# A change to a kernel

A Trainium2 kernel in raw Bass. Each change is traced through the code before it is run; then its result is given, and at the end why.

## The inputs

From the reference program:

~~~python
kernel_name = 'mk_adj_ffn_d2_adj_r2_1c24be'
~~~

The reference program's inputs, by name, type and shape:

~~~text
x: float32 [4096, 128]
adj: float32 [4096, 4096]
L0_gnn_W_in1: float32 [128, 256]
L0_gnn_b_in1: float32 [256]
L0_gnn_W_out1: float32 [256, 256]
L0_gnn_b_out1: float32 [256]
L0_gnn_W_self1: float32 [128, 256]
L0_gnn_b_self1: float32 [256]
L0_gnn_g1: float32 [256]
L0_gnn_be1: float32 [256]
L0_gnn_W_in2: float32 [256, 128]
L0_gnn_b_in2: float32 [128]
L0_gnn_W_out2: float32 [128, 128]
L0_gnn_b_out2: float32 [128]
L0_gnn_W_self2: float32 [256, 128]
L0_gnn_b_self2: float32 [128]
L0_gnn_g2: float32 [128]
L0_gnn_be2: float32 [128]
L0_ffn_gate_w: float32 [128, 8]
L0_ffn_gate_b: float32 [8]
L0_ffn_w1: float32 [8, 128, 512]
L0_ffn_b1: float32 [8, 512]
L0_ffn_w2: float32 [8, 512, 128]
L0_ffn_b2: float32 [8, 128]
L1_gnn_W: float32 [128]
L1_ffn_route_id: int32 [64]
L1_ffn_Wi: float32 [256, 128]
L1_ffn_bi: float32 [256]
L1_ffn_Wr: float32 [2, 16, 256, 256]
L1_ffn_br: float32 [2, 16, 256]
L1_ffn_Ws: float32 [2, 1, 256, 256]
L1_ffn_bs: float32 [2, 1, 256]
L1_ffn_Wo: float32 [128, 256]
L1_ffn_bo: float32 [128]
~~~

## The kernel

This version passes the check below. Parts that the changes do not touch are left out, as marked.

~~~python
from contextlib import ExitStack
import concourse.bass as bass
from concourse import mybir
F32 = mybir.dt.float32
BF16 = mybir.dt.bfloat16
I8 = mybir.dt.int8
I32 = mybir.dt.int32
U32 = mybir.dt.uint32
ALU = mybir.AluOpType
ACT = mybir.ActivationFunctionType
AX = mybir.AxisListType
ds = bass.ds
P = 128
N = 4096
D = 128
DH = 256
NT = N // P
BT = 4
BW = BT * P
NB = N // BW
# ... lines 21 to 24 left out
E1 = 8
# ... lines 26 to 40 left out
SB = BW // SEG
KH = DH // P
L2 = 2
SH = SB // 2
# ... lines 45 to 54 left out
INF = float("inf")
BIG = 1.0e4
NOWHERE = 1.0e6
CW = 2048
NC = HALF // CW
def build(nc, A, out):
    ctx = ExitStack()
    with ctx:
        def sb(name, shape, dt=F32):
            return ctx.enter_context(nc.sbuf_tensor(name, shape, dt))
        def pb(name, shape, dt=F32):
            return ctx.enter_context(nc.psum_tensor(name, shape, dt))
        def sem(name):
            return ctx.enter_context(nc.semaphore(name))
        thr_d = nc.dram_tensor("thr_d", [NB, BW], F32).ap()
        disp_d = nc.dram_tensor("disp_d", [E1 * CAP, ROW], F32).ap()
        y_d = nc.dram_tensor("y_d", [N, D], F32).ap()
        w_d = nc.dram_tensor("w_d", [L2 * E2, P, KH * DH], F32).ap()
        ring = [[sb(f"ring{s}{h}", [P, HALF]) for h in range(2)] for s in range(2)]
        S = sb("S", [P, NT * D])
        U = sb("U", [P, NT * D])
        R = sb("R", [P, NT * D])
        ident = sb("ident", [P, P])
        ones = sb("ones", [P, P])
        onesb = sb("onesb", [P, P], BF16)
        tri = sb("tri", [P, P], BF16)
        W = sb("W", [P, 2 * DH + KH * 2 * D])
        W_io = W[:, 0:DH]
        W_s1 = W[:, DH:2 * DH]
        W_us = W[:, 2 * DH:].rearrange("p (k c) -> p k c", k=KH, c=2 * D)
        w_s = W[:, 0:L2 * KH * DH]
        b_us = sb("b_us", [P, 2 * D])
        gb1 = sb("gb1", [P, 2 * KH])
        wgate = sb("wgate", [P, E1])
        rb = sb("rb", [P, NT])
        ne = sb("ne", [P, NT])
        neg_half = sb("neg_half", [P, 8])
        flags = sb("flags", [1, NB], I32)
        small = sb("small", [P, 96])
        sumc, rs_, ws_, rw_, nn = [small[:, 4 * i:4 * i + 4] for i in range(5)]
        ms, nm = [small[:, 64 + 4 * i:68 + 4 * i] for i in range(2)]
        rbp = [small[:, 72 + 4 * i:76 + 4 * i] for i in range(2)]
        smax, cdiff, bad1 = [small[:, 28 + i:29 + i] for i in range(3)]
        bad = small[:, 31:32].bitcast(BF16)[:, 0:1]
        ve = small[:, 32:40]
        rstd = small[:, 40:48]
        csum = [small[:, 48 + 8 * i:48 + 8 * i + 2 * NC] for i in range(2)]
        st6 = sb("st6", [P, 8 * 6])
        mv = sb("mv", [P, 8 * 2])
        WORK = 24 * 256 + 88
        work = sb("work", [P, WORK])
        def part(at, n):
            return work[:, at:at + n]
        pA, thr, aT = [part(BW * i, BW) for i in range(3)]
        hT = [part(BW * i, BW) for i in (3, 4)]
        own = part(5 * BW, BW)
        z1 = part(6 * BW, BT * DH)
        h1T = part(8 * BW, KH * BW)
        junk = part(10 * BW, CW // 4).bitcast(I8)
        turned_sums = part(11 * BW, BW)
        p2T, xb, o2, hnT, msk = [part(BW * i, BW) for i in range(5)]
        thr2 = [part(BW * (5 + i), BW) for i in range(2)]
        rows = part(7 * BW, BT * ROW)
        at = 7 * BW + BT * ROW
        g2, be2 = part(at, D), part(at + D, D)
        at += 2 * D
        lg, ex, sc, cw, w8, ends, gbc, shift = [part(at + 32 * i, 32) for i in range(8)]
        at += 256
        lmax, esum, slot_f, tok, over, limit = [part(at + 4 * i, 4) for i in range(6)]
        at += 24
        off, placed, gsum = [part(at + E1 * i, E1) for i in range(3)]
        at += 3 * E1
        idx = part(at, BT).bitcast(U32)
        at += 4
        oh = part(at, 16).bitcast(BF16)
        at += 16
        rb4 = part(at, 4)
        at += 4
        gate_rows = part(at, E1 * D)
        at += E1 * D
# ... lines 135 to 141 stand in the diff
        early = 7 * BW - (F1 + FK * D + D + FK)
        assert early >= at + F1 + FK * D and early >= 4 * BW
        e_w1 = [part(early, F1), part(at, F1)]
        e_w2 = [part(early + F1, FK * D), part(at + F1, FK * D)]
        at = 7 * BW
        e_b2 = [part(early + F1 + FK * D, D), part(at, D)]
        e_b1 = [part(early + F1 + FK * D + D, FK), part(at + D, FK)]
        at += D + FK
        e_idx = [part(at + 8 * i, CT).bitcast(U32) for i in range(2)]
        at += 16
        e_xT = U[:, 0:CAP]
        e_hm = U[:, CAP:(1 + FK) * CAP]
        e_y = [R[:, CAP * i:CAP * (i + 1)] for i in range(2)]
        e_lim, e_sub = [R[:, CAP * (2 + i):CAP * (3 + i)] for i in range(2)]
        e_odd = R[:, CAP * 4:CAP * 5].bitcast(I32)
        e_tags = [R[:, CAP * 5 + 2 * CT * i:CAP * 5 + 2 * CT * (i + 1)].rearrange("p (t c) -> p t c", t=CT, c=2) for i in range(2)]
        w_i = part(at, DH)
        at += DH
        w_o = part(at, KH * D)
        at += KH * D
        b_o = part(at, D)
        at += D
        b_i = part(at, KH)
        b_r = part(at + KH, L2 * KH * E2)
        at += KH + L2 * KH * E2
        b_s = part(at, L2 * KH)
        w_g = part(at + L2 * KH, 1)
        at += L2 * KH + 1
        route_sb = part(at, N // SEG)[0:1].bitcast(I32)
        assert at + N // SEG <= WORK
        F2_INPUTS = [(w_i, "WiT"), (w_o, "WoT"), (b_o, "bo_bc"), (b_i, "bi"), (b_r, "br"), (b_s, "bs"),
                     (w_g, "gnn_W"), (route_sb[:, :], "route")]
        oT, x3_even, hn3, hT3, ob = [part(BW * i, BW) for i in range(5)]
        x3_odd = part(at + N // SEG, BW)
        assert at + N // SEG + BW <= WORK
        def x3_of(k):
            return (x3_even, x3_odd)[k % 2]
        h_b = part(5 * BW, KH * BW)
        h_a = U[:, 0:KH * BW]
        wst = [ring[0][1][:, KH * DH * i:KH * DH * (i + 1)] for i in range(L2 * SB)]
        SLICE = 4
        NS = L2 * E2 // SLICE
        def slice_of(i):
            l, c = i // (NS // L2), i % (NS // L2)
            return ring[0][l][:, c * SLICE * KH * DH:(c + 1) * SLICE * KH * DH].rearrange("p (e n) -> p e n", e=SLICE, n=KH * DH)
        STORED = ((), (), (0,), (1,), (2, 3), (4,), (5, 6), (7,))
        HC = D // 2
        NQ = NT // 2
        QP = NQ // 4
        SW = BW // 2
        tf = [ring[0][0][:, NQ * HC * i:NQ * HC * (i + 1)] for i in range(4)]
        T1, T2, T3, T4n = [v.rearrange("p (q c) -> p q c", q=NQ, c=HC) for v in tf]
        def form_buffer(v):
            return v.rearrange("p (q c) -> p q c", q=QP, c=SW)
        at = 4 * NQ * HC
        S1 = [form_buffer(ring[0][0][:, at + QP * SW * i:at + QP * SW * (i + 1)]) for i in range(2)]
        at += 2 * QP * SW
        S2 = [form_buffer(ring[0][0][:, at + QP * SW * i:at + QP * SW * (i + 1)]) for i in range(2)]
        at = KH * BW + 2 * BW
        S4 = [form_buffer(U[:, at + QP * SW * i:at + QP * SW * (i + 1)]) for i in range(2)]
        Eh = W[:, 0:SW]
        Fh = W[:, SW:2 * SW]
        Fx = W[:, 2 * SW:3 * SW]
        Ex = W[:, 3 * SW:4 * SW]
        def parts(qq):
            v = ring[1][qq // 2][:, qq % 2 * QUART:(qq % 2 + 1) * QUART].rearrange("p (q j i c) -> p q j i c", q=QP, j=2, i=2, c=SW)
            return v[:, :, 0, 0, :], v[:, :, 1, 0, :], v[:, :, 0, 1, :], v[:, :, 1, 1, :]
        rows_of = S.rearrange("p (q j d c) -> p q j d c", q=NQ, j=2, d=2, c=HC)
        B11, B12, B21, B22 = rows_of[:, :, 0, 0, :], rows_of[:, :, 0, 1, :], rows_of[:, :, 1, 0, :], rows_of[:, :, 1, 1, :]
        SPLIT = range(1, NB)
        def quarters_done(b, qq):
            return 3 + (b - 1) * 4 + qq + 1
        def group_rows(g, m):
            at = m * BW + g * SH % SB * SEG
            return (h_b, h_a)[g * SH // SB][:, at:at + SH * SEG]
        HW = BW // 2
        H2 = BT // 2
        def turned(k, g, pair, m):
            if k == NB:
                return (T, PA)[g % 2][m][:, pair * P:(pair + 1) * P]
# ... lines 222 to 227 left out
        def tiles(ap, n=BT, w=D):
            return ap.rearrange("p (t d) -> p t d", t=n, d=w)
# ... lines 230 to 319 left out
        s_gate_part = sem("s_gate_part")
        s_gate_sum = sem("s_gate_sum")
        s_gsum = sem("s_gsum")
        s_l2 = sem("s_l2")
# ... lines 324 to 396 left out
        def alone(eng):
            eng.sem_inc(ticks[eng], 1)
# ... lines 399 to 403 left out
        def store_half(eng, h):
            n = BT // 2
            at = (NB - 1) * BT + h * n
            eng.dma_start(out_t[:, at:at + n, :], tiles(ob[:, h * n * D:(h + 1) * n * D], n)).then_inc(s_last[h], 16)
        block = ctx.enter_context(nc.Block())
        @block.sync
        def _(sp):
# ... lines 411 to 415 left out
                done = s_ring[slot_of(0)][n // 2] if n % 2 else s_half[n // 2]
                sp.dma_start(ring[slot_of(0)][n // 4][:, n % 4 * wide:(n % 4 + 1) * wide],
                             adjc[ds(blk(0), 1), :, n * wide:(n + 1) * wide].rearrange("o p n -> (o p) n")).then_inc(done, 16)
            load_x(0)
            load_x(1)
            for n in range(XC):
                load_eighth(n)
                if n + 2 < XC:
                    load_x(n + 2)
            for dst, name in WEIGHTS:
                sp.dma_start(dst, A[name]).then_inc(s_wts, 16)
            for q in range(4):
                load_quarter(sp, adjc, blk(1), slot_of(1), q)
            def store_thr(k):
                sp.wait_ge(s_clean, k + 1)
                alone(sp)
                sp.dma_start(thr_d[blk(k):blk(k) + 1, :], thr[0:1, :]).then_inc(s_thrst, 16)
            y_rows = y_d.rearrange("(p t) d -> p (t d)", p=P)
            def empty_buffers(k, q):
                if k == 2:
                    for n in range(q * NZ // 4, (q + 1) * NZ // 4):
                        sp.dma_start(y_rows[:, n * BW:(n + 1) * BW], zeros).then_inc(s_fill, 16)
                if k == 3:
                    n = E1 * CAP // 4
                    sp.dma_start(disp_d[q * n:(q + 1) * n, :].rearrange("(p t) r -> p (t r)", p=P), fill).then_inc(s_fill, 16)
            def refill(k):
                for q in range(4):
                    load_quarter(sp, adjc, blk(k), slot_of(k), q)
                    empty_buffers(k, q)
            sp.wait_ge(s_zero, 1)
            for k in range(NB):
                store_thr(k)
                if k + 2 < NB:
                    refill(k + 2)
            sp.wait_ge(s_thrst, 16 * NB)
            def block_inputs(j, slot):
                sp.wait_ge(s_clean2, j - 1)
                alone(sp)
                sp.dma_start(thr2[slot][:, :], thr_d[ds(j, 1), :].to_broadcast([P, BW])).then_inc(s_thr2[slot], 16)
            def load_xb(j):
                sp.wait_ge(s_x1, j + 1)
                alone(sp)
                sp.dma_start(tiles(xb), x_t[:, ds(j * BT, BT), :]).then_inc(s_xb, 16)
            def tail_inputs():
                sp.wait_ge(s_u2u, 2 * NB)
                sp.wait_ge(s_own, NB)
                sp.dma_start(g2, A["g2_bc"]).then_inc(s_wts2, 16)
                sp.dma_start(be2, A["be2_bc"]).then_inc(s_wts2, 16)
                sp.dma_start(gbc, A["gate_b_bc"]).then_inc(s_wts2, 16)
                sp.dma_start(gate_rows, A["gate_rows"]).then_inc(s_gate_rows, 16)
                sp.dma_start(w_s, A["WsT"]).then_inc(s_wself, 16)
            def refill2(j, slot):
                for n, q in enumerate(ORDER2):
                    if n < 3:
                        sp.wait_ge(s_quart2, (j - 2) * 3 + n + 1)
                    else:
                        sp.wait_ge(s_agg2, j - 1)
                    alone(sp)
                    load_quarter(sp, adjc, j, slot, q)
                    if n == 1:
                        if j == 2:
                            tail_inputs()
                        load_xb(j - 2)
                block_inputs(j, slot)
            for j in range(2, NB):
                refill2(j, 1 - j % 2)
            load_xb(NB - 2)
            for n, q in enumerate(ORDER2):
                if n < 3:
                    sp.wait_ge(s_quart2, (NB - 2) * 3 + n + 1)
                else:
                    sp.wait_ge(s_agg2, NB - 1)
                load_quarter(sp, adjT, 0, 1, q)
            load_xb(NB - 1)
            def load_weights(e, par):
                sp.dma_start(e_w1[par], A["w1"][ds(e, 1)].rearrange("o p f -> (o p) f")).then_inc(s_ein[par], 16)
                sp.dma_start(e_w2[par], A["w2"][ds(e, 1)].rearrange("o p f -> (o p) f")).then_inc(s_ein[par], 16)
                sp.dma_start(e_b1[par], A["b1"][ds(e, 1)].rearrange("o p f -> (o p) f")).then_inc(s_ein[par], 16)
                sp.dma_start(e_b2[par], A["b2_bc"][ds(e, 1)].rearrange("o p f -> (o p) f")).then_inc(s_ein[par], 16)
            sp.wait_ge(s_clean2, NB)
# ... lines 496 to 502 stand in the diff
                    sp.wait_ge(s_quart2, (NB - 1) * 3 + n + 1)
                else:
                    sp.wait_ge(s_agg2, NB)
                at = q % 2 * QUART
                sp.dma_start(ring[0][q // 2][:, at:at + QUART], A["Wr"][q // 2, :, at:at + QUART]).then_inc(s_ring[0][q], 16)
            sp.wait_ge(s_sc, 16 * NT)
            def load_rows(e, par):
                sp.dma_start(tiles(e_rows[par], CT, ROW), disp_t[:, ds(e * CT, CT), :]).then_inc(s_rin[par], 16)
            load_rows(0, 0)
            load_rows(1, 1)
            load_weights(1, 1)
            for dst, name in F2_INPUTS:
                sp.dma_start(dst, A[name]).then_inc(s_wts3, 16)
            for e in range(2, E1):
                sp.wait_ge(s_xTp, e - 1)
                sp.wait_ge(s_tags, e - 1)
                alone(sp)
                load_rows(e, e % 2)
                sp.wait_ge(s_ye, e)
                alone(sp)
                load_weights(e, e % 2)
                for i in STORED[e]:
                    sp.wait_ge(s_pre, i + 1)
                    alone(sp)
                    sp.dma_start(w_d[SLICE * i:SLICE * (i + 1)].rearrange("e p n -> p e n"), slice_of(i)).then_inc(s_wkept, 16)
            for par in range(2):
                sp.wait_ge(s_sc2[par], 16 * CT * E1 // 2)
            for c, (lo, hi) in enumerate(CHUNKS):
                sp.dma_start(tiles(R[:, lo * D:hi * D], hi - lo), y_t[:, lo:hi, :]).then_inc(s_yin[c], 16)
            def load_group(k, g):
                if k > 1:
                    sp.wait_ge(s_wu, (k - 2) * (L2 * SB) + (g + 1) * SH)
                    alone(sp)
                for n in range(g * SH, (g + 1) * SH):
                    l, s = n // SB, n % SB
                    e = sp.value_load(route_sb[0:1, ds((k - 1) * SB + s, 1)], min_val=0, max_val=E2 - 1)
                    sp.dma_start(wst[n], w_d[ds(e + l * E2, 1)].rearrange("o p n -> (o p) n")).then_inc(s_wg[g], 16)
            def refill3(b, q):
                if b - 1 in SPLIT:
                    sp.wait_ge(s_quart3, quarters_done(b - 1, q))
                elif q < 3:
                    sp.wait_ge(s_quart3, q + 1)
                else:
                    sp.wait_ge(s_agg3, 1)
                alone(sp)
                load_quarter(sp, adjT, b, 1, q)
            sp.wait_ge(s_wts3, 16 * len(F2_INPUTS))
            sp.wait_ge(s_wkept, 16 * NS)
            refill3(1, 0)
            refill3(1, 1)
            load_group(1, 0)
            load_group(1, 1)
            refill3(1, 2)
            refill3(1, 3)
            load_group(1, 2)
            load_group(1, 3)
            for b in range(2, NB):
                refill3(b, 0)
                refill3(b, 1)
                load_group(b, 0)
                load_group(b, 1)
                refill3(b, 2)
                load_group(b, 2)
                load_group(b, 3)
                refill3(b, 3)
            for g in range(NG):
                load_group(NB, g)
            sp.wait_ge(s_out, NB + 1)
            alone(sp)
            store_half(sp, 0)
            sp.wait_ge(s_stored, 16 * (NB - 1))
            for h in range(2):
                sp.wait_ge(s_last[h], 16)
        @block.scalar
        def _(act):
            def check(k, q):
                slot = slot_of(k)
                if q == 0 and k >= 2:
                    act.wait_ge(s_bad, k - 1)
                    alone(act)
                if k == 0:
                    act.wait_ge(s_half[q], 16)
                act.wait_ge(s_ring[slot][q], (k // 2 + 1) * 16)
                alone(act)
                for col in range(q * NC // 2, (q + 1) * NC // 2):
                    src = ring[slot][col // NC][:, col % NC * CW:(col % NC + 1) * CW]
                    act.drain()
                    last = nc.scalar.activation(junk, src, ACT.Gelu, scale=GELU_SCALE, accum_out=csum[slot][:, col:col + 1])
                if q == 3:
                    last.then_inc(s_cnt, 1)
            def evac_hT(k):
                act.wait_ge(s_hTp, k + 1)
                nc.scalar.copy(hT[k % 2], T[0][:, :]).then_inc(s_hT, 1)
            def normalise(k):
                act.wait_ge(s_rstd, k + 1)
                alone(act)
                for t in range(BT):
                    zt = z1[:, t * DH:(t + 1) * DH]
                    last = nc.scalar.activation(zt, zt, ACT.Identity, bias=nm[:, t:t + 1], scale=rstd[:, t:t + 1])
                last.then_inc(s_z, 1)
            def relu_h1(k):
                if k == 0:
                    act.wait_ge(s_wts, 16 * len(WEIGHTS))
                act.wait_ge(s_zT, k + 1)
                for f in range(KH):
                    last = nc.scalar.activation(h1T[:, f * BW:(f + 1) * BW], T[f][:, :], ACT.Relu,
                                                bias=gb1[:, KH + f:KH + f + 1], scale=gb1[:, f:f + 1])
                last.then_inc(s_h1T, 1)
            act.wait_ge(s_const, 1)
            for q in range(4):
                check(0, q)
            evac_hT(0)
            for k in range(1, NB):
                evac_hT(k)
                check(k, 0)
                check(k, 1)
                normalise(k - 1)
                relu_h1(k - 1)
                check(k, 2)
                check(k, 3)
            normalise(NB - 1)
            relu_h1(NB - 1)
            def step2(k, slot, rnd, prev, nxt):
                if not prev:
                    return
                act.wait_ge(s_agg2, k)
# ... lines 629 to 641 stand in the diff
                    act.wait_ge(s_hn2p, 1)
                    nc.scalar.copy(hnT, T[1][:, :]).then_inc(s_hn2T, 1)
                if k == NB:
                    act.wait_ge(s_shift, 1)
                    for t in range(BT):
                        at = (NB - 1) * BW + t * D
                        last = nc.scalar.activation(rows[:, t * ROW:t * ROW + D], S[:, at:at + D], ACT.Identity,
                                                    bias=placed[:, BT + t:BT + t + 1], scale=rstd[:, t:t + 1])
                    last.then_inc(s_rows, 1)
                act.wait_ge(s_l2, k)
                nc.scalar.activation(ex, lg, ACT.Exp).then_inc(s_ex, 1)
            peeled(act, step2, lambda k: step2(k, 0, 0, True, False))
            def expert(e, par):
                act.wait_ge(s_xTp, e + 1)
                nc.scalar.copy(e_xT[:, 0:BW], T[0][:, :])
                nc.scalar.copy(e_xT[:, BW:CAP], T[1][:, 0:CAP - BW]).then_inc(s_xT, 1)
                act.wait_ge(s_ein[par], (e // 2 + 1) * 64)
                if e == E1 - 1:
                    for n, (lo, hi) in enumerate(LPARTS):
                        for f in range(FK):
                            q = n * FK + f
                            act.wait_ge(s_h1, e * (2 * FK) + q + 1)
                            nc.scalar.activation(e_hm[:, f * CAP + lo * P:f * CAP + hi * P], HB[q % 4][:, 0:(hi - lo) * P],
                                                 ACT.Relu, bias=e_b1[par][:, f:f + 1]).then_inc(s_hm, 1)
                    return
                for q in range(2 * FK):
                    f, c = q // 2, q % 2
                    act.wait_ge(s_h1, e * (2 * FK) + q + 1)
                    nc.scalar.activation(e_hm[:, f * CAP + c * CAP // 2:f * CAP + (c + 1) * CAP // 2], HB[q % 4][:, 0:CAP // 2],
                                         ACT.Relu, bias=e_b1[par][:, f:f + 1]).then_inc(s_hm, 1)
            for e in range(E1):
                expert(e, e % 2)
            act.wait_ge(s_wts3, 16 * len(F2_INPUTS))
            act.wait_ge(s_fin2, 1)
            for c, (lo, hi) in enumerate(CHUNKS):
                if c >= FIRST:
                    act.wait_ge(s_rstd3, c + 1)
                    alone(act)
                    for t in range(lo, hi):
                        last = nc.scalar.activation(S[:, t * D:(t + 1) * D], R[:, t * D:(t + 1) * D], ACT.Identity,
                                                    bias=nm3[:, t:t + 1], scale=rstd3[:, t:t + 1])
                    last.then_inc(s_hid2, 1)
            def last_inputs():
                for h in range(2):
                    act.wait_ge(s_hn3p, NB + h)
                    nc.scalar.copy(hT3[:, h * HW:(h + 1) * HW], T[h][:, h * HW:(h + 1) * HW]).then_inc(s_hT3, 1)
                for h in range(2):
                    act.wait_ge(s_h0p, NB + h)
                    for m in range(KH):
                        last = nc.scalar.activation(h_last[:, m * BW + h * HW:m * BW + (h + 1) * HW], O[h][:, m * HW:(m + 1) * HW],
                                                    ACT.Relu, bias=b_i[:, m:m + 1])
                    last.then_inc(s_h0, 1)
                for g in range(NG):
                    act.wait_ge(s_la, g + 1)
                    alone(act)
                    rows = group_rows(g, 0)
                    nc.scalar.activation(rows, rows, ACT.Relu).then_inc(s_l, 1)
            def scaled_sum(k):
                act.wait_ge(s_agg3, k)
                act.wait_ge(s_oTt, k)
                nc.scalar.activation(oT, PA[1][:, :], ACT.Copy, scale=w_g[:, 0:1]).then_inc(s_oT, 1)
            def step3(k, slot, rnd, prev, nxt):
                if not prev:
                    for s in range(SB):
                        e = act.value_load(route_sb[0:1, ds((NB - 1) * SB + s, 1)], min_val=0, max_val=E2 - 1)
                        last = nc.scalar.copy(b_last[:, :, s:s + 1], b_r.rearrange("p (lm e) -> p lm e", lm=L2 * KH, e=E2)[:, :, ds(e, 1)])
                    last.then_inc(s_bl, 1)
                    return
                if k == NB:
                    last_inputs()
                    return
                if k == 1:
                    scaled_sum(1)
                act.wait_ge(s_hn3p, k)
                nc.scalar.copy(hT3, T[1][:, :]).then_inc(s_hT3, 1)
                act.wait_ge(s_h0p, k)
                for m in range(KH):
                    last = nc.scalar.activation(h_a[:, m * BW:(m + 1) * BW], O[m][:, :], ACT.Relu, bias=b_i[:, m:m + 1])
                last.then_inc(s_h0, 1)
                for n in range(L2 * SB):
# ... lines 722 to 747 left out
        def _(pool):
# ... lines 749 to 758 left out
            def inv_sqrt(n, var, s_in, at_in, s_out, nth, ve=ve, rstd=rstd):
# ... lines 760 to 764 left out
                nc.gpsimd.tensor_tensor(rstd[:, 0:n], ve[:, 0:n], neg_half[:, 0:1].to_broadcast([P, n]), ALU.pow).then_inc(s_out, 1)
            mv8 = tiles(mv[:, :], 8, 2)
            nc.gpsimd.memset(at_last, 0.0)
            for c, (lo, hi) in enumerate(XPARTS):
                inv_sqrt(hi - lo, tiles(mv0, NT, 2)[:, lo:hi, 1], s_mv0, c + 1, s_rstd0, c + 1, ve0[:, lo:hi], rstd0[:, lo:hi])
# ... lines 770 to 781 left out
            nc.gpsimd.memset(tiles(fill, 10, ROW)[:, :, D + 1], NOWHERE).then_inc(s_zero, 1)
            def moments(k):
# ... lines 784 to 788 left out
                nc.gpsimd.tensor_tensor(rstd[:, 0:BT], ve[:, 0:BT], neg_half[:, 0:1].to_broadcast([P, BT]), ALU.pow)
                pool.drain()
                nc.gpsimd.tensor_tensor(nm, nm, rstd[:, 0:BT], ALU.mult).then_inc(s_rstd, 1)
            def own_T2(k):
# ... lines 793 to 795 left out
                nc.gpsimd.tensor_tensor(tiles(own), tiles(U[:, at]), ne[:, blk(k) * BT:(blk(k) + 1) * BT].unsqueeze(2).to_broadcast([P, BT, D]), ALU.mult)
# ... lines 797 to 808 left out
            def step2(k, slot, rnd, prev, nxt):
                if not prev:
                    return
                for nth in (2 * k - 1, 2 * k):
                    pool.wait_ge(s_mv2, nth)
                    alone(pool)
                    nc.gpsimd.tensor_tensor(rstd[:, 0:BT], ve[:, 0:BT], neg_half[:, 0:1].to_broadcast([P, BT]), ALU.pow).then_inc(s_rstd2, 1)
# ... lines 816 to 833 left out
            for c, (lo, hi) in enumerate(CHUNKS):
                pool.wait_ge(s_mv3, c + 1)
                alone(pool)
                power = nc.gpsimd.tensor_tensor(rstd3[:, lo:hi], ve3[:, lo:hi], neg_half[:, 0:1].to_broadcast([P, hi - lo]), ALU.pow)
# ... lines 838 to 844 left out
            def store_rows(k):
                pool.wait_ge(s_out, k + 1)
                alone(pool)
                nc.gpsimd.dma_start(out_t[:, ds((k - 1) * BT, BT), :], tiles(ob)).then_inc(s_stored, 16)
            def add_bias(k, normed):
                pool.wait_ge(s_hn3, normed)
                alone(pool)
                nc.gpsimd.tensor_tensor(tiles(x3_of(k)), tiles(x3_of(k)), b_o.unsqueeze(1).to_broadcast([P, BT, D]), ALU.add).then_inc(s_x3b, 1)
# ... lines 853 to 858 left out
            for h in range(2):
                some = slice(h * H2, (h + 1) * H2)
                inv_sqrt(H2, mv8[:, some, 1], s_mv4, NB + h, s_rstd4, first_power + NB + h, ve[:, some], rstd[:, some])
# ... lines 862 to 864 left out
        def _(dve):
            mv8 = tiles(mv[:, :], 8, 2)
# ... lines 867 to 886 left out
            def moments_x(c):
# ... lines 888 to 896 left out
                nc.vector.memset(tiles(S[:, lo * D:hi * D], hi - lo)[:, :, LAST:D], 1.0)
# ... lines 898 to 910 left out
            def verdict(k):
# ... lines 912 to 915 left out
                nc.vector.tensor_reduce(cdiff, csum[slot_of(k)], AX.X, ALU.add)
                dve.drain()
                nc.vector.tensor_reduce(smax, sumc, AX.X, ALU.max)
# ... lines 919 to 921 left out
                nc.vector.tensor_tensor(tiles(empties), identb.unsqueeze(1).to_broadcast([P, BT, P]), nn.unsqueeze(2).to_broadcast([P, BT, P]),
                                        ALU.mult).then_inc(s_diag, 1)
            def row_of_sums(src):
                nc.vector.transpose(fix_turn, src)
                dve.drain()
                nc.vector.tensor_reduce(pA[:, 0:16], fix_turn.rearrange("p (b j) -> p b j", b=16, j=32), AX.X, ALU.add)
# ... lines 928 to 931 left out
                nc.vector.tensor_reduce(tot, pA[0:32, 0:64].rearrange("p (r b) -> p b r", r=4, b=16), AX.X, ALU.add)
                dve.drain()
                nc.vector.tensor_copy(fix_turn[0:32, :].rearrange("p (b j) -> p b j", b=16, j=32), tot.unsqueeze(2).to_broadcast([32, 16, 32]))
# ... lines 935 to 993 left out
            def self_rows(k):
                for u in range(2):
                    dve.wait_ge(s_self, k * 2 + u + 1)
                    alone(dve)
                    some = slice(u * 2 * DH, (u + 1) * 2 * DH)
                    nc.vector.tensor_copy(z1[:, some], O[u][:, :]).then_inc(s_zpre, 1)
# ... lines 1000 to 1013 left out
            def layer2_inputs(k):
                dve.drain()
                for u in range(2):
# ... lines 1017 to 1023 left out
                    nc.vector.tensor_tensor(tiles(U[:, cols], 2), src[:, :, 0:D], b_us[:, 0:D].unsqueeze(1).to_broadcast([P, 2, D]), ALU.add)
                    nc.vector.tensor_tensor(tiles(R[:, cols], 2), src[:, :, D:2 * D], b_us[:, D:2 * D].unsqueeze(1).to_broadcast([P, 2, D]),
# ... lines 1026 to 1045 left out
            def fold_weights():
                dve.wait_ge(s_wts, 16 * len(WEIGHTS))
                alone(dve)
                for kk in range(KH):
                    nc.vector.tensor_scalar(t_in1d[:, kk * P:(kk + 1) * P], t_in1T[:, kk * P:(kk + 1) * P],
                                            t_in1T[:, kk * P + LAST:kk * P + LAST + 1], None, ALU.subtract)
                dve.drain()
                nc.vector.tensor_copy(tiles(t_in1d, KH, P)[:, :, LAST], t_bin1).then_inc(s_wprep, 1)
                nc.vector.tensor_tensor(b_us[:, D:2 * D], b_us[:, D:2 * D], t_bs2, ALU.add)
                dve.wait_ge(s_wprod, 1)
                nc.vector.tensor_copy(W_s1, SR[:, 0:DH])
                nc.vector.tensor_copy(W_io, O[0][:, 0:DH])
                nc.vector.tensor_copy(W_us[:, :, 0:D], tiles(O[1][:, 0:2 * D], KH))
                nc.vector.tensor_copy(b_us[:, 0:D], O[1][:, 2 * D:3 * D]).then_inc(s_wready, 1)
                dve.drain()
            def tail(k):
                aggregate(k)
                column_sums(k)
                verdict(k)
                mask_if_needed(k)
                empty_rows(k)
                scales(k)
                if k == 0:
                    self_rows(0)
                dve.drain()
                out_tiles(k)
                moments(k)
                layer2_inputs(k)
            fold_weights()
            for k in range(1, NB):
                tail(k - 1)
                self_rows(k)
            tail(NB - 1)
            dve.wait_ge(s_own, NB)
            dve.drain()
            def mask2(j, slot, landed):
                for q in range(4):
                    dve.wait_ge(s_ring[slot][q], landed)
                    alone(dve)
                flag = dve.value_load(flags[0:1, ds(j, 1)], min_val=0, max_val=2 * P)
                with dve.If(flag > 0):
                    mask_block(slot, thr2[slot], msk)
                dve.drain().then_inc(s_clean2, 1)
            def lnorm_stats(src):
                stats(src, BT)
                dve.drain()
                nc.vector.tensor_scalar(ve[:, 0:BT], mv8[:, 0:BT, 1], LN_EPS, None, ALU.add).then_inc(s_mv2, 1)
            def lnorm_scale(k, which):
                dve.wait_ge(s_rstd2, k * 2 - 1 + which)
                alone(dve)
            def e3(ap):
                return tiles(ap, BT, E1)
            def bce(ap):
                return ap.unsqueeze(2).to_broadcast([P, BT, E1])
            def bct(ap):
                return ap.unsqueeze(1).to_broadcast([P, BT, E1])
            rows3 = tiles(rows, BT, ROW)
            def normed_rows(x1, tiles_of):
                for t in tiles_of:
                    nc.vector.tensor_scalar(rows[:, t * ROW:t * ROW + D], x1[t], mv8[:, t, 0:1], rstd[:, t:t + 1], ALU.subtract, ALU.mult)
            def add_branch(k):
                j = k - 1
                nc.vector.tensor_copy(rb4, rb[:, ds(j * BT, BT)])
                dve.wait_ge(s_t2, k + 1)
                alone(dve)
                dve.drain()
                for t in range(BT):
                    c = slice(t * D, (t + 1) * D)
                    last = nc.vector.scalar_tensor_tensor(o2[:, c], T[0][:, c], rb4[:, t:t + 1], R[:, ds(j * BW + t * D, D)], ALU.mult, ALU.add)
                last.then_inc(s_t2u, 1)
                dve.drain()
                ot = [o2[:, t * D:(t + 1) * D] for t in range(BT)]
                lnorm_stats(lambda t: ot[t])
                for t in range(BT):
                    nc.vector.scalar_tensor_tensor(ot[t], ot[t], mv8[:, t, 0:1], g2, ALU.subtract, ALU.mult)
                dve.drain()
                lnorm_scale(k, 0)
                for t in range(BT):
                    nc.vector.scalar_tensor_tensor(ot[t], ot[t], rstd[:, t:t + 1], be2, ALU.mult, ALU.add)
                dve.drain()
                dve.wait_ge(s_xb, k * 16)
                alone(dve)
# ... lines 1128 to 1145 stand in the diff
                    dve.wait_ge(s_sc, (k - 1) * (16 * BT))
# ... lines 1147 to 1156 stand in the diff
                    nc.vector.tensor_scalar(placed[:, 0:BT], mv8[:, 0:BT, 0], -1.0, None, ALU.mult)
                dve.drain()
                lnorm_scale(k, 1)
                nc.vector.tensor_tensor(e3(shift), e3(shift), bce(rstd[:, 0:BT]), ALU.mult)
# ... lines 1161 to 1173 stand in the diff
                    dve.wait_ge(s_lg, 1)
                    alone(dve)
                    nc.vector.tensor_tensor(e3(lg), e3(SR[:, 0:BT * E1]), bce(rstd[:, 0:BT]), ALU.mult)
                if k < NB:
                    nc.vector.tensor_scalar(tok, tok, float(BW), None, ALU.add)
                dve.drain()
                nc.vector.tensor_tensor(lg, lg, shift, ALU.add)
                dve.drain()
                nc.vector.tensor_reduce(lmax, e3(lg), AX.X, ALU.max)
                dve.drain()
                nc.vector.tensor_tensor(e3(sc), e3(lg), bce(lmax), ALU.is_equal)
                dve.drain()
                nc.vector.tensor_tensor(sc, sc, w8, ALU.mult)
                nc.vector.tensor_tensor(e3(lg), e3(lg), bce(lmax), ALU.subtract).then_inc(s_l2, 1)
                dve.drain()
                nc.vector.tensor_reduce(over, e3(sc), AX.X, ALU.max)
                dve.drain()
                nc.vector.tensor_tensor(e3(oh), e3(sc), bce(over), ALU.is_equal).then_inc(s_oh, 1)
                dve.drain()
                nc.vector.tensor_tensor(cw, ends, oh, ALU.mult)
                dve.wait_ge(s_ex, k)
                alone(dve)
                nc.vector.tensor_reduce(esum, e3(ex), AX.X, ALU.add)
                dve.drain()
                nc.vector.tensor_reduce(limit, e3(cw), AX.X, ALU.add)
                nc.vector.reciprocal(rows3[:, :, D], esum)
                dve.drain()
                if k < NB - 1:
                    dve.wait_ge(s_thr2[k % 2], (k + 1) // 2 * 16)
                    alone(dve)
                    mask2(k + 1, k % 2, (k + 1) // 2 * 16 + 64)
                dve.wait_ge(s_cum, k)
                alone(dve)
                nc.vector.tensor_tensor(e3(cw), e3(SM[:, 0:BT * E1]), bct(off), ALU.add)
                dve.drain()
                nc.vector.tensor_tensor(cw, cw, oh, ALU.mult)
                dve.drain()
                nc.vector.tensor_reduce(slot_f, e3(cw), AX.X, ALU.add)
                dve.drain()
                nc.vector.tensor_tensor(over, slot_f, limit, ALU.is_gt)
                dve.drain()
                nc.vector.scalar_tensor_tensor(idx, over, NOWHERE, slot_f, ALU.mult, ALU.add).then_inc(s_idx, 1)
                if k < NB:
                    nc.vector.tensor_reduce(placed, SM[:, BT * E1:2 * BT * E1].rearrange("p (t e) -> p e t", t=BT, e=E1), AX.X, ALU.add)
                    dve.drain()
                    nc.vector.tensor_tensor(off, off, placed, ALU.add)
                dve.drain()
            dve.wait_ge(s_const, 3)
            dve.wait_ge(s_wts2, 48)
            dve.wait_ge(s_gsum, 1)
            alone(dve)
            nc.vector.tensor_copy(gsum, SR[:, BT * E1:(BT + 1) * E1])
            dve.drain()
            def step2(k, slot, n_rnd):
                add_branch(k)
                route(k)
            def self_weights():
                dve.wait_ge(s_wself, 16)
                alone(dve)
                for l in range(L2):
                    for kk in range(KH):
                        diag = w_s[:, (l * KH + kk) * DH + kk * P:(l * KH + kk) * DH + (kk + 1) * P]
                        nc.vector.tensor_tensor(diag, diag, ident[:, :], ALU.add)
            for k in range(1, NB - 1):
                step2(k, k % 2, (k + 1) // 2)
                if k == 3:
                    self_weights()
            for k in (NB - 1, NB):
                add_branch(k)
                route(k)
            dve.wait_ge(s_agg2, NB)
            nc.vector.memset(small[:, 4:8], 0.0).then_inc(s_hm, 4)
            nc.vector.memset(small[:, 8:12], 0.0).then_inc(s_out, 1)
            nc.vector.memset(small[:, 12:16], 0.0).then_inc(s_ye, 1)
            nc.vector.memset(small[:, 16:20], 0.0).then_inc(s_oT, 2)
            nc.vector.memset(small[:, 20:24], 0.0).then_inc(s_oTt, 1)
            def tags(e, par):
                dve.wait_ge(s_rin[par], (e // 2 + 1) * 16)
                alone(dve)
                nc.vector.tensor_copy(e_tags[par], tiles(e_rows[par], CT, ROW)[:, :, D:D + 2]).then_inc(s_tags, 1)
                dve.drain()
            def expert(e, par, rnd):
                def read(n):
# ... lines 1257 to 1259 left out
                    return nc.vector.tensor_tensor(tiles(e_y[par][:, lo * D:hi * D], hi - lo), tiles(YB[n][:, 0:(hi - lo) * D], hi - lo),
                                                   e_b2[par].unsqueeze(1).to_broadcast([P, hi - lo, D]), ALU.add)
# ... lines 1262 to 1305 left out
            def add_self(i):
# ... lines 1307 to 1310 left out
                shared = w_s[:, l * KH * DH:(l + 1) * KH * DH].unsqueeze(1).to_broadcast([P, SLICE, KH * DH])
# ... lines 1312 to 1332 left out
            def moments_y(c):
# ... lines 1334 to 1342 left out
                last = nc.vector.tensor_scalar(ve3[:, lo:hi], tiles(mv3, NT, 2)[:, lo:hi, 1], LN_EPS, None, ALU.add)
                if c >= FIRST:
                    last = nc.vector.tensor_scalar(nm3[:, lo:hi], tiles(mv3, NT, 2)[:, lo:hi, 0], -1.0, None, ALU.mult)
# ... lines 1346 to 1365 left out
            def relu_rows(k, g):
# ... lines 1367 to 1369 left out
                for m in range(KH):
                    src = (T, PA)[g % 2][m][:, 0:SH * SEG]
                    bias = b_last[:, l * KH + m, s:s + SH].unsqueeze(2).to_broadcast([P, SH, SEG])
                    add = nc.vector.tensor_tensor(tiles(group_rows(g, m), SH, SEG), tiles(src, SH, SEG), bias, ALU.add)
# ... lines 1374 to 1449 left out
            def add_outer(b):
# ... lines 1451 to 1459 left out
                else:
                    dve.drain()
                    for half, some in ((Eh, slice(0, SW)), (Fh, slice(SW, BW))):
                        nc.vector.scalar_tensor_tensor(oT[:, some], PA[1][:, some], w_g[:, 0:1], half, ALU.mult, ALU.add).then_inc(s_oT, 1)
# ... lines 1464 to 1540 left out
        def _(pe):
# ... lines 1542 to 1558 left out
            def products(X, slot, lo, hi, s_quarter, order=range(NT), bank=None):
                out_T = PA[slot if bank is None else bank]
                for n in range(lo, hi):
                    t = order[n]
                    mm = nc.tensor.matmul(out_T[:, :], X[:, t * D:(t + 1) * D], ring[slot][t // HT][:, (t % HT) * BW:(t % HT + 1) * BW],
# ... lines 1564 to 1847 left out
            def routed(k, g):
                l, half = g * SH // SB, g % (SB // SH)
# ... lines 1850 to 1860 left out
                for pair in range(SH // 2):
                    s0 = half * SH + 2 * pair
# ... lines 1863 to 1950 left out
def kernel(**inputs):
# ... lines 1952 to 1964 left out
    L = {
# ... lines 1966 to 1978 left out
        "gate_rows": bc(_np.ascontiguousarray(g["L0_ffn_gate_w"].T)),
# ... lines 1980 to 2007 left out
~~~

## The check

Each version is built for the chip and then run in the instruction-level simulator with its race detector on. The run must end, and the outputs must be finite and agree with the reference within bounds. A version can fail by a data race, a semaphore race, a deadlock, NaN or inf, wrong values, a read of memory that it has not written, or a refusal by the build. The simulator fills memory that was never written with NaN and refuses most reads of bytes that still belong to an earlier tile.

## Change 1, to the kernel above

~~~diff
--- before.py
+++ after.py
@@ -135,7 +135,6 @@
         gate_part = [part(at, BW), hnT, msk]
         assert at + BW <= WORK
         BY_ROWS = range(1, NB)
-        HALVES = 2 * BT
         at = 0
         e_rows = [part(at + CT * ROW * i, CT * ROW) for i in range(2)]
         at += 2 * CT * ROW
@@ -496,7 +495,7 @@
             alone(sp)
             for n, q in enumerate(ORDER2):
                 if n == 2:
-                    sp.wait_ge(s_gate_sum, (NB - 1) * HALVES)
+                    sp.wait_ge(s_gate_sum, (NB - 1) * BT)
                     alone(sp)
                     load_weights(0, 0)
                 if n < 3:
@@ -629,13 +628,12 @@
                 act.wait_ge(s_t2, k)
                 nc.scalar.copy(p2T, PA[1 - slot][:, :]).then_inc(s_p2, 1)
                 if k in BY_ROWS:
-                    for n in range(HALVES):
-                        act.wait_ge(s_gate_part, (k - 1) * HALVES + n + 1)
+                    for t in range(BT):
+                        act.wait_ge(s_gate_part, (k - 1) * BT + t + 1)
                         alone(act)
-                        part_of = gate_part[n % len(gate_part)]
                         for i in range(E1 // 2):
-                            some = part_of[:, i * D:(i + 1) * D]
-                            at = n * (E1 // 2) + i
+                            some = gate_part[t % 2][:, i * D:(i + 1) * D]
+                            at = t * E1 + i
                             last = nc.scalar.activation(some, some, ACT.Copy, accum_out=lg[:, at:at + 1])
                         last.then_inc(s_gate_sum, 1)
                 else:
@@ -1128,18 +1126,20 @@
                 x1 = S[:, ds(j * BW, BW)]
                 nc.vector.scalar_tensor_tensor(x1, o2, 0.0, xb, ALU.max, ALU.add).then_inc(s_x1, 1)
                 dve.drain()
-            def gate_products(k, x1, halves):
+            def gate_products(k, x1, t):
                 half = E1 // 2
-                if k == 1 and halves[0] == 0:
+                x1_t = x1[t].unsqueeze(1).to_broadcast([P, half, D])
+                if k == 1 and t == 0:
                     dve.wait_ge(s_gate_rows, 16)
                     alone(dve)
-                for n in halves:
-                    t, h = n // 2, n % 2
-                    if n >= len(gate_part):
-                        dve.wait_ge(s_gate_sum, (k - 1) * HALVES + n + 1 - len(gate_part))
-                        alone(dve)
-                    nc.vector.tensor_tensor(tiles(gate_part[n % len(gate_part)], half), x1[t].unsqueeze(1).to_broadcast([P, half, D]),
-                                            tiles(gate_rows[:, h * half * D:(h + 1) * half * D], half), ALU.mult).then_inc(s_gate_part, 1)
+                if t >= 2:
+                    dve.wait_ge(s_gate_sum, (k - 1) * BT + t - 1)
+                    alone(dve)
+                nc.vector.tensor_tensor(tiles(gate_part[t % 2], half), x1_t, tiles(gate_rows[:, 0:half * D], half), ALU.mult).then_inc(s_gate_part, 1)
+                nc.vector.tensor_tensor(tiles(gate_part[2], half), x1_t, tiles(gate_rows[:, half * D:E1 * D], half), ALU.mult)
+                dve.drain()
+                nc.vector.tensor_reduce(lg[:, t * E1 + half:(t + 1) * E1], tiles(gate_part[2], half), AX.X, ALU.add)
+                dve.drain()
             def route(k):
                 j = k - 1
                 if k > 1:
@@ -1147,10 +1147,10 @@
                     alone(dve)
                 x1 = [S[:, ds(j * BW + t * D, D)] for t in range(BT)]
                 if k in BY_ROWS:
-                    gate_products(k, x1, range(0, 3))
+                    gate_products(k, x1, 0)
                 lnorm_stats(lambda t: x1[t])
                 if k in BY_ROWS:
-                    gate_products(k, x1, range(3, 4))
+                    gate_products(k, x1, 1)
                 nc.vector.tensor_tensor(e3(shift), bct(gsum), bce(mv8[:, 0:BT, 0]), ALU.mult)
                 nc.vector.tensor_copy(rows3[:, :, D + 1], tok)
                 if k == NB:
@@ -1161,13 +1161,13 @@
                 if k == NB:
                     nc.vector.tensor_tensor(placed[:, BT:2 * BT], placed[:, 0:BT], rstd[:, 0:BT], ALU.mult).then_inc(s_shift, 1)
                 else:
-                    gate_products(k, x1, range(4, 5))
+                    gate_products(k, x1, 2)
                     normed_rows(x1, range(BT))
-                    gate_products(k, x1, range(5, HALVES))
+                    gate_products(k, x1, 3)
                 dve.drain()
                 nc.vector.tensor_tensor(shift, gbc, shift, ALU.subtract)
                 if k in BY_ROWS:
-                    dve.wait_ge(s_gate_sum, k * HALVES)
+                    dve.wait_ge(s_gate_sum, k * BT)
                     alone(dve)
                     nc.vector.tensor_tensor(e3(lg), e3(lg), bce(rstd[:, 0:BT]), ALU.mult)
                 else:
~~~

### Trace

1. Hunks in order.
 - Layout: `HALVES = 2 * BT` (8) goes. `gate_part = [part(at, BW), hnT, msk]` stays.
 - sync: the wait before `load_weights(0, 0)` goes from `(NB - 1) * HALVES` to `(NB - 1) * BT`.
 - scalar: loop over t in 0..3 instead of n in 0..7, over `gate_part[t % 2]`, summing into `lg[:, t*E1+i]`, i in 0..3.
 - vector `gate_products`: per tile t, one product into `gate_part[t % 2]` with an increment, one into `gate_part[2]` (msk) without, then a reduce into the upper four columns of `lg`.
 - vector `route`: calls with t = 0, 1, 2, 3 in place of ranges; the final wait becomes `k * BT`.

2. Constants. NB = 4096/512 = 8, BT = 4, BW = 512, E1 = 8, D = 128. `BY_ROWS` is 1..7. Half is 4, so each product is 4*128 = 512 columns, exactly one buffer of BW. `gate_rows[:, half*D:E1*D]` is columns 512..1023 of a 1024-wide part. Shapes agree.

3. Are the `lg` columns still all written? Formerly `at = n*4 + i` with n = 2t+h, that is 8t+4h+i. Now scalar writes 8t+0..3 and vector writes `lg[:, t*E1+half:(t+1)*E1]`, 8t+4..7. For t = 0: 0..3 and 4..7; t = 3: 24..27 and 28..31. All 32 are covered once, by disjoint bytes. The reduce of `tiles(gate_part[2], 4)` over X gives [P, 4], matching its output. Expert order is kept: the second half of `gate_rows` belongs to experts 4..7.

4. Semaphore counts. `s_gate_part` rises once per t, so 4 per k. Scalar waits `(k-1)*BT + t + 1`: k=1 gives 1..4, k=4 gives 13..16, k=7 gives 25..28. `s_gate_sum` rises once per t by `last.then_inc`. Vector ends with `wait_ge(s_gate_sum, k * BT)`: 4, 16, 28. Sync waits 7*4 = 28, reached at the end of k = 7. No count is unreachable.

5. Could buffers 0 and 1 be overwritten too early? For t = 2, vector waits `(k-1)*BT + 1`, the sum of t = 0, which used buffer 0. For t = 3 it waits +2, the sum of t = 1, buffer 1. At the next k, t = 0 and 1 reuse buffers after `wait_ge(s_gate_sum, k*BT)` passed in the previous `route`. Each reuse follows the scalar sum that frees it.

6. Is there a cycle? Vector at t = 2 waits for a scalar sum that needs only t = 0's increment, already issued. Scalar reaches its loop after `act.wait_ge(s_t2, k)` and the copy to `p2T`; vector's `add_branch(k)` already waits `s_t2`. Nothing points back.

7. Vector's own hazards on msk and `lg`. The Trainium skill's vector page warns that a same-engine read after write is not safe by itself. Here `dve.drain()` sits between the msk product and the reduce, and another after the reduce. So t+1's product into msk follows the finished read. `mask2(k+1)` also uses msk on vector and ends with `dve.drain().then_inc(s_clean2, 1)`; the drains of `route` precede it. The earlier `lg` readers are closed: scalar's `Exp` over `lg` is awaited by `dve.wait_ge(s_ex, k)`.
 All operands are FP32 in SBUF, and the broadcast on input 0 was used before. x1 is complete by the drain ending the printed part of `add_branch`.

8. Now the sync wait again: what does it protect? `load_weights(0, 0)` writes `e_w1[0]`, `e_w2[0]`, `e_b2[0]`, `e_b1[0]`, the range [early, 7*BW) of `work`, with `early >= 4 * BW`. Three buffers are candidates among `gate_part`. `part(at, BW)` lies above 7*BW. hnT is [1536, 2048), below 4*BW. msk is [2048, 2560), the only one that the range can reach.

9. Does it reach msk? F1 and FK are defined in left-out lines. CAP follows from `fill`, ten rows per partition per quarter: 8*CAP/4/128 = 10, so CAP = 640 and CT = 5. If F1 = FK*128, then early = 3584 - (256*FK + 128 + FK). FK = 4 gives 2428, inside msk, overlapping columns 2428..2559. FK = 3 gives 2685, outside. The assert `early >= at + F1 + FK*D` with ROW near 130 gives 1300 + 1024 = 2324 <= 2428, so FK = 4 fits; FK = 5 does not. The sync wait on `s_gate_sum` supports overlap: thr2 at [2560, 3584) has its last `mask2` use covered by `s_clean2`, leaving msk as the buffer that the gate wait would guard. The value itself is not printed.

10. With overlap, is msk free when `s_gate_sum` reaches 28? Formerly each use of msk was read by scalar, whose sum raised `s_gate_sum`, so the full count covered it. Now follow k = 7, t = 3. Vector issues the product into `gate_part[1]` with `.then_inc(s_gate_part, 1)`, bringing it to 28. Scalar may start at once, do four activations, and raise `s_gate_sum` to 28. Meanwhile vector still has `tensor_tensor(tiles(gate_part[2], half), ...)`, a drain, and a `tensor_reduce` reading msk. Nothing after these raises `s_gate_sum`; the 28 says nothing about them.

11. Does another sync wait order it? Before the loop stands `sp.wait_ge(s_clean2, NB)`: the last `mask2` is `mask2(7)`, called in `route(6)`, before `route(7)`. The iterations n = 0, 1 wait `s_quart2` at 7*3+1 = 22 and 23, tensor-engine quarters of the last block. Those need block 7 clean, which was settled in `route(6)`; the tensor engine's interleaving is left out, so a wait of it on `s_oh` of `route(7)` before quarter 1 cannot be excluded. But such a chain would have made the sync gate wait needless. `wait_ge(s_agg2, NB)` comes after the weight load. No printed line orders vector's last msk accesses before the DMA.

12. How close in time? The product is 512 fp32 at one per cycle plus overhead, then a reduce of the same length; scalar's four short accumulating activations take a similar time. The DMA's fixed latency may let the bytes survive, so values could well be right. An ordering-based detector still sees the DMA write to [2428, 2560) unordered against vector's write and read of msk.

13. The removed name: `HALVES` is used nowhere else in the printed lines; the tensor engine's left-out code has no evident need of it. Space is unchanged.

14. Weighing. Counts, columns, reuse and drains hold. The fault is the third buffer, which changed reader from scalar to vector while sync's release still counts only scalar sums. It depends on the overlap inferred in step 9 and the missing order in step 11. The forecast is a data race on msk between the weight load for expert 0 and the last gate product and reduce of k = 7.

Verdict before the run: it fails with a data race (chance of passing: 19 in 100).

### Result

The version failed with a data race.

~~~text
RaceCondition: Single-core race (core 0)
WRITE(work) without proper synchronization with prior op READ(work) which is DVE instruction #958, but this WRITE is only synchronized with DVE instructions through #956. The current op is SDMA packets on HWDGE queue of SP (qSPDynamicHW) engines 0,1,2,3,4,5,6,7,8,9,10,11,12,13,14,15 (#119 on engine 0).
Prior Instruction I-10023 : DVE TensorReduce out=[dt.float32@work_set+4388:[[6232, 128], [1, 4]]] in=[dt.float32@work_set+2048:[[6232, 128], [128, 4], [1, 128]]] op=AluOpType.add axis=AxisListType.X 
Current Instruction I-277 :  SP DMACopy out=[dt.float32@work_set+2428:[[6232, 128], [1, 512]]] in=[dt.float32@in_w1_set:[[512, 128], [1, 512]]] queue=qSPDynamicHW mode=Copy oob_is_err=True cce_op=AluOpType.bypass single_packet=False ant_dge_precooked=True  update:S[s_ein0]+=16
~~~

## Trying a fix

Step 10 found it: `TensorReduce` #958 reads `work` columns 2048..2559, the DMA writes from 2428, and SP is synchronized only through #956. The wait before `load_weights(0, 0)` must cover that reduce; `s_l2` at `NB - 1` follows both it and scalar's sums, leaving `gate_products` untouched.

~~~diff
--- before.py
+++ after.py
@@ -496,5 +496,5 @@
             for n, q in enumerate(ORDER2):
                 if n == 2:
-                    sp.wait_ge(s_gate_sum, (NB - 1) * BT)
+                    sp.wait_ge(s_l2, NB - 1)
                     alone(sp)
                     load_weights(0, 0)
~~~

In `route(7)` vector waits for `s_gate_sum` 28, then drains and raises `s_l2` to 7, so both readers are finished. No further DMA is needed between those points, so no cycle is added. The increment to 8 follows the counted ones on the same engine and is no semaphore race. The risks are a left-out increment of `s_l2` and another race that this one hid; both look small. Chance of passing: 90 in 100.

The patched version passed the check.

The pass confirms that a wait for vector's later `s_l2` removes the reported race without a deadlock, and that no other race showed; the patched version was not run on a chip. The patch cures the fault and keeps the whole change except the rewritten sync wait. It orders more than the reduce needs: the expert 0 weight load now also waits for the later steps of `route(7)`, from the subtraction of `shift` from `gbc` up to the subtraction that raises `s_l2`. An increment of its own on the drain after the last reduce would also follow the reads of msk; that was not run. The printed code shows no second place to mend.

## Why change 1 failed

The rule is in the Trainium skill's overview: engines run in parallel and only semaphores order them, so a wait covers only work that its count follows from. Before the change scalar read all three gate buffers, and the count 7 * 8 = 56 covered msk's last use. After it vector reads msk itself, and the last sum, which brings `s_gate_sum` to 28, follows only the product into `gate_part[1]`, issued before the last product and reduce on msk.

On a chip nothing stops the DMA from overwriting msk before the reduce reads it; whether latency hides this is not run.

The trace in hindsight. Step 10 decided it. Step 9 rested on left-out F1 and FK and inferred FK = 4; the message confirms the start 2428 and a 512-wide `e_w1`. Step 11 left open whether an unseen tensor-engine wait orders the two; the message settles that none does for the reduce. Step 12's timing remark was a guess, and the runs leave it open. The reduce's output, 4388, is likely the t = 3 call, provided ROW is 130.

To carry over. When a scratch buffer's last reader moves to another engine, recheck every wait that frees the bytes for a later writer, a DMA or another engine: that wait, or another before the write, must follow the new reader's completion, not only the old one's.
